# A change to a kernel

A Trainium2 kernel in raw Bass. Each change is traced through the code before it is run; then its result is given, and at the end why.

## The inputs

From the reference program:

~~~python
kernel_name = 'mk_seq_preln_d2_jaxref_r8_327f8a'
~~~

The reference program's inputs, by name, type and shape:

~~~text
L0_attn_h: float32 [4, 1024, 128]
L0_attn_W0: float32 [128, 384]
L0_attn_W1: float32 [128, 384]
L0_ffn_router_w: float32 [128, 8]
L0_ffn_router_b: float32 [8]
L0_ffn_W1: float32 [8, 128, 512]
L0_ffn_b1: float32 [8, 512]
L0_ffn_W2: float32 [8, 512, 128]
L0_ffn_b2: float32 [8, 128]
L1_attn_rms1_w: float32 [128]
L1_attn_rms2_w: float32 [128]
L1_attn_in_proj_w: float32 [512, 128]
L1_attn_conv_w: float32 [256, 4]
L1_attn_conv_b: float32 [256]
L1_attn_x_proj_w: float32 [40, 256]
L1_attn_dt_proj_w: float32 [256, 8]
L1_attn_dt_proj_b: float32 [256]
L1_attn_A_log: float32 [256, 16]
L1_attn_D_skip: float32 [256]
L1_attn_out_proj_w: float32 [128, 256]
L1_attn_fc1_w: float32 [256, 128]
L1_attn_fc1_b: float32 [256]
L1_attn_fc2_w: float32 [256, 256]
L1_attn_fc2_b: float32 [256]
L1_attn_fc3_w: float32 [128, 256]
L1_attn_fc3_b: float32 [128]
L1_ffn_wqkv: float32 [2, 128, 1536]
L1_ffn_q_scale: float32 [2, 64]
L1_ffn_k_scale: float32 [2, 64]
L1_ffn_wo: float32 [2, 512, 128]
L1_ffn_ln_g: float32 [2, 128]
L1_ffn_ln_b: float32 [2, 128]
L1_ffn_w1: float32 [2, 128, 682]
L1_ffn_b1: float32 [2, 682]
L1_ffn_w2: float32 [2, 341, 128]
L1_ffn_b2: float32 [2, 128]
~~~

## The kernel

This version passes the check below. Parts that the changes do not touch are left out, as marked.

~~~python
from contextlib import ExitStack
import numpy as np
import concourse.bass as bass
from concourse import mybir
F32 = mybir.dt.float32
BF16 = mybir.dt.bfloat16
U32 = mybir.dt.uint32
ACT = mybir.ActivationFunctionType
ALU = mybir.AluOpType
AX_X = mybir.AxisListType.X
P = 128
SEQS = 4
T = 1024
CH = 512
CHUNKS = T // CH
ALL = SEQS * T
# ... lines 17 to 19 left out
def done(t):
    return t + 1 + PRIME
def freed(t):
    return t - 1 + PRIME
# ... lines 24 to 35 left out
def semaphores(ctx, nc, stage, names):
    made = [nc.alloc_semaphore(f"{stage}_{n}") for n in names.split()]
    ctx.callback(nc.clear_and_free_semaphores, made)
    return made
def load_constants(nc, mem, dram):
    with ExitStack() as ctx:
        (loaded,) = semaphores(ctx, nc, "init", "loaded")
        block = ctx.enter_context(nc.Block())
        @block.sync
        def _(sp):
            n = 0
            for name in ("centre", "mean", "ident"):
                sp.dma_start(mem[name][:], dram[name]).then_inc(loaded, 16)
                n += 16
            sp.wait_ge(loaded, n)
def layer_norm(nc, mem, name, source, into, shifted=False, rms_into=None, loads=(), arriving=None):
# ... lines 52 to 57 left out
    with ExitStack() as ctx:
        def sb(what, shape):
            return ctx.enter_context(nc.sbuf_tensor(f"{name}_{what}", shape, F32))
# ... lines 61 to 65 left out
        bank = [ctx.enter_context(nc.psum_tensor(f"{name}_bank{n}", [P, CH], F32)) for n in range(8)]
        loaded, moved, centred, squared, variance, logged, rooted, through = semaphores(
# ... lines 68 to 70 left out
        if loads:
            @block.sync
            def _(sp):
# ... lines 74 to 78 left out
                for to, of in loads:
                    sp.dma_start(to, of).then_inc(loaded, 16)
                sp.wait_ge(loaded, 16 * len(loads))
                if arriving is not None:
                    for n in arrived:
                        sp.wait_ge(n, 16 * (ALL // CH // AHEAD))
# ... lines 85 to 152 left out
def min_gru(nc, mem, dram):
    x = mem["x"]
    LAYERS = ((0, 0), (1, 2))
    with ExitStack() as ctx:
        def sb(name, shape, dt=F32):
            return ctx.enter_context(nc.sbuf_tensor(f"gru_{name}", shape, dt))
# ... lines 159 to 163 left out
        cand, update, keep, gate, value, scan, mix = (
            sb(name, [P, 2, 2, CH]) for name in "cand update keep gate value scan mix".split())
        bank = [[ctx.enter_context(nc.psum_tensor(f"gru_bank{layer}{g}", [P, CH], F32)) for g in range(3)]
                for layer in range(2)]
# ... lines 168 to 176 left out
        def _(pe):
            prime(pe, "gates")
            def step(b, k, live):
                for layer, lag in LAYERS:
                    if live(lag):
# ... lines 182 to 184 left out
                        pe.wait_ge(s["fed"][layer], freed(t + 1))
                        pe.wait_ge(s["keep"][layer], freed(t + 1))
# ... lines 187 to 192 left out
        def _(act):
            prime(act, "cand update gate keep")
            def step(b, k, live):
                for layer, lag in LAYERS:
                    if live(lag):
                        t = b * 2 + k - lag
                        act.wait_ge(s["gates"][layer], done(t))
                        act.wait_ge(s["h"][layer], freed(t))
# ... lines 201 to 206 left out
        def _(pool):
            prime(pool, "off")
            pool.sem_inc(x_done, PRIME)
            def step(b, k, live):
                if live(3):
                    t = b * 2 + k - 3
                    pool.wait_ge(s["h"][1], done(t))
                    nc.gpsimd.tensor_tensor(x[:, cols(t)], x[:, cols(t)], mix[:, 1, 1 - k], ALU.add
                                            ).then_inc(x_done, 1)
                for layer, lag in LAYERS:
                    if live(lag):
                        t = b * 2 + k - lag
                        pool.wait_ge(s["scan"][layer], done(t))
                        if layer == 0:
                            pool.wait_ge(s["h"][0], freed(t))
                        else:
                            pool.wait_ge(x_done, freed(t))
# ... lines 224 to 227 left out
        def _(dve):
            prime(dve, "low fed value scan gated h")
            def step(b, k, live):
                scanned = [(layer, b * 2 + k - lag) for layer, lag in LAYERS if live(lag)]
                def feed(layer, t):
# ... lines 233 to 236 left out
                    nc.vector.scalar_tensor_tensor(value[:, layer, k], bank[layer][0][:], 0.0, cand[:, layer, k],
                                                   ALU.max, ALU.add).then_inc(s["fed"][layer], 1)
# ... lines 239 to 241 left out
                for layer, t in mixed:
                    dve.wait_ge(s["off"][layer], done(t))
                    dve.wait_ge(s["keep"][layer], done(t))
                    nc.vector.tensor_tensor(mix[:, layer, 1 - k], mix[:, layer, 1 - k], keep[:, layer, 1 - k],
                                            ALU.mult).then_inc(s["gated"][layer], 1)
                for layer, t in mixed:
                    dve.wait_ge(s["gated"][layer], done(t))
                    to = h[1][:, cols(t)] if layer == 0 else mix[:, 1, 1 - k]
                    nc.vector.tensor_tensor(to, mix[:, layer, 1 - k], h[layer][:, cols(t)], ALU.add
# ... lines 251 to 253 left out
                for layer, t in scanned:
                    dve.wait_ge(s["fed"][layer], done(t))
                    dve.wait_ge(s["update"][layer], done(t))
                    nc.vector.tensor_tensor(value[:, layer, k], value[:, layer, k], update[:, layer, k], ALU.mult
                                            ).then_inc(s["value"][layer], 1)
                for layer, t in scanned:
                    dve.wait_ge(s["value"][layer], done(t))
                    dve.wait_ge(s["gate"][layer], done(t))
                    dve.wait_ge(s["off"][layer], freed(t))
                    start = 0.0 if k == 0 else scan[:, layer, 0, CH - 1:CH]
                    if k == 1:
                        dve.wait_ge(s["scan"][layer], freed(t + 1))
                    nc.vector.tensor_tensor_scan(scan[:, layer, k], gate[:, layer, k], value[:, layer, k], start,
                                                 ALU.mult, ALU.add).then_inc(s["scan"][layer], 1)
            steps(dve, step, CHUNKS, 3)
MOE = ("experts_ready cleared_tile cleared logits biased best "
       "same preferred first chosen turned rows "
       "ranked totals totals_copied running ahead further blocks ends base based slot own_slot slots expert_no clipped "
       "block_expert scattered spare owned emptied loaded0 loaded1 columns_turned columns picked up act down out stored0 stored1 "
       "back added")
E = 8
PARTS = 4
TOKEN_TILES = ALL // P
GROUP = 4
PAIRS = -(-(TOKEN_TILES + E - 1) // (2 * GROUP))
BLOCKS = PAIRS * 2 * GROUP
ROW = P + 1
def experts(nc, mem, dram):
    x, mean, ident = mem["x"], mem["mean"], mem["ident"]
    with ExitStack() as ctx:
        def sb(name, shape, dt=F32):
            return ctx.enter_context(nc.sbuf_tensor(f"moe_{name}", shape, dt))
        normed = sb("normed", [P, ALL])
        router = sb("router", [P, E])
        router_b = sb("router_b", [P, E])
        order = sb("order", [P, E])
        before = sb("before", [P, P])
        index = sb("index", [P, BLOCKS])
        going = sb("going", [P, E * TOKEN_TILES])
# ... lines 293 to 299 stand in the diff
        layer_norm(nc, mem, "moe_norm", x, normed, loads=[
            (router[:], dram["router_w"]), (router_b[:], dram["router_b"].partition_broadcast(P)),
            (order[:], dram["order"].partition_broadcast(P)), (before[:], dram["before"]),
            (numbers[:], dram["numbers"]),
# ... lines 304 to 310 stand in the diff
        rows = sb("rows", [P, TOKEN_TILES, ROW])
        total = sb("total", [P, E, TOKEN_TILES])
        running = sb("running", [P, E, TOKEN_TILES])
        ahead = sb("ahead", [P, E, TOKEN_TILES])
        further = sb("further", [P, E, TOKEN_TILES])
        blocks = sb("blocks", [P, E])
        ends = sb("ends", [P, E])
        base = sb("base", [P, E])
        own_slot = sb("own_slot", [P, TOKEN_TILES])
        slots = sb("slots", [P, TOKEN_TILES], U32)
        passed = sb("passed", [1, BLOCKS, E])
        expert_no = sb("expert_no", [1, BLOCKS])
        block_expert = sb("block_expert", [1, BLOCKS], U32)
        slot_rows = sb("slot_rows", [P, 2, GROUP, ROW])
        columns = sb("columns", [P, 2, GROUP * P])
# ... lines 326 to 332 stand in the diff
        from_experts = nc.dram_tensor("moe_from_experts", (ALL + BLOCKS * P, P), F32, kind="Internal").ap()
        bank = [ctx.enter_context(nc.psum_tensor(f"moe_bank{n}", [P, CH], F32)) for n in range(8)]
        s = dict(zip(MOE.split(), semaphores(ctx, nc, "moe", MOE)))
        loaded, stored = (s["loaded0"], s["loaded1"]), (s["stored0"], s["stored1"])
        (expert_weights,) = semaphores(ctx, nc, "moe", "expert_weights")
        returned = semaphores(ctx, nc, "moe", " ".join(f"returned{n}" for n in range(2 * SEQS)))
        block = ctx.enter_context(nc.Block())
        def group_of(scratch, n):
            return scratch[n * GROUP * P:(n + 1) * GROUP * P].rearrange("(j p) d -> p j d", p=P)
        @block.sync
        def _(sp):
# ... lines 344 to 350 stand in the diff
                            dram["moe_w2"][e].rearrange("(c p) n -> p c n", p=P))]
            for to, of in loads:
                sp.dma_start(to, of).then_inc(expert_weights, 16)
            sp.wait_ge(expert_weights, 16 * len(loads))
            sp.sem_inc(s["experts_ready"], 1)
            sp.wait_ge(s["scattered"], 16 * TOKEN_TILES)
            for n in range(2 * PAIRS):
                if n >= 2:
                    sp.wait_ge(s["columns_turned"], n - 1 + PRIME)
                    sp.wait_ge(s["owned"], n - 1)
                sp.dma_start(slot_rows[:, n % 2], group_of(to_experts, n)).then_inc(loaded[n % 2], 16)
            for n in range(2):
                sp.wait_ge(stored[n], 16 * GROUP * PAIRS)
            for t in range(2 * SEQS):
                sp.dma_start(rows[:, 4 * t:4 * t + 4, 0:P],
                             from_experts[t * CH:(t + 1) * CH].rearrange("(j p) d -> p j d", p=P)
# ... lines 367 to 370 left out
        def _(pe):
            for name in "logits turned columns_turned up down".split():
                pe.sem_inc(s[name], PRIME)
            for t in range(2 * SEQS):
                k = t % 2
                if t >= 2:
                    pe.wait_ge(s["biased"], freed(t))
# ... lines 378 to 381 left out
                if t >= 2:
                    pe.wait_ge(s["rows"], freed(t))
# ... lines 384 to 387 left out
            pe.wait_ge(s["chosen"], done(2 * SEQS - 1))
            everyone = chosen[:].rearrange("p t e -> p (t e)")
# ... lines 390 to 394 left out
            with pe.Fori(0, PAIRS) as b:
                for g in range(2):
                    n = b * 2 + g
                    pe.wait_ge(loaded[g], b * 16 + 16)
                    pe.wait_ge(s["columns"], freed(n))
                    for j in range(GROUP):
                        last = nc.tensor.transpose(bank[g][:, j * P:(j + 1) * P], slot_rows[:, g, j, 0:P], ident[:])
                    last.then_inc(s["columns_turned"], 1)
                for m in range(2 * GROUP + 1):
                    if m < 2 * GROUP:
                        i = b * 2 * GROUP + m
                        g, j = divmod(m, GROUP)
                        if j == 0:
                            pe.wait_ge(s["columns"], done(b * 2 + g))
                        pe.wait_ge(s["picked"], done(i))
                        pe.wait_ge(s["act"], freed(i))
                        for c in range(PARTS):
                            last = nc.tensor.matmul(bank[2 + m % 2][:, c * P:(c + 1) * P],
                                                    w1_now[:, m % 4, c * P:(c + 1) * P],
                                                    columns[:, g, j * P:(j + 1) * P], start=True, stop=True)
                        last.then_inc(s["up"], 1)
                    if m >= 1:
                        i = b * 2 * GROUP + m - 1
                        g, j = divmod(m - 1, GROUP)
                        if j == 0:
                            pe.wait_ge(s["out"], freed(b * 2 + g))
# ... lines 421 to 430 stand in the diff
                    pe.wait_ge(s["added"], t - 1)
                for j in range(4):
                    last = nc.tensor.transpose(bank[6 + t % 2][:, j * P:(j + 1) * P], rows[:, 4 * t + j, 0:P],
                                               ident[:])
# ... lines 435 to 449 stand in the diff
                for m in range(2 * GROUP):
                    i = b * 2 * GROUP + m
                    act.wait_ge(s["up"], done(i))
                    act.wait_ge(s["down"], freed(i))
                    for c in range(PARTS):
# ... lines 455 to 463 stand in the diff
            pool.wait_ge(s["slots"], 1)
            pool.wait_ge(s["cleared"], 16 * 2 * PAIRS)
            pool.wait_ge(s["rows"], done(2 * SEQS - 1))
            for n in range(TOKEN_TILES):
                nc.gpsimd.indirect_dma_start(to_experts, bass.IndirectOffsetOnAxis(slots[:, n:n + 1], 0),
                                             rows[:, n], None).then_inc(s["scattered"], 16)
            pool.wait_ge(s["scattered"], 16 * TOKEN_TILES)
            for n in range(BLOCKS):
                g, j = divmod(n, GROUP)
                if j == 0:
                    pool.wait_ge(s["owned"], g + 1)
                    pool.wait_ge(s["out"], g + 1 + PRIME)
                nc.gpsimd.indirect_dma_start(from_experts, bass.IndirectOffsetOnAxis(owners[:, n:n + 1], 0),
                                             out_rows[:, g % 2, j], None).then_inc(stored[g % 2], 16)
                if j == GROUP - 1 and g >= 1:
                    pool.wait_ge(stored[(g - 1) % 2], 16 * GROUP * ((g - 1) // 2 + 1))
                    pool.sem_inc(s["emptied"], 1)
            for n in range(2):
# ... lines 482 to 490 stand in the diff
            nc.vector.tensor_copy(rows[:, :, P], numbers[:, 0:TOKEN_TILES])
            nc.vector.tensor_scalar(slots_before[:], index[:], float(P), None, ALU.mult)
            with dve.Fori(0, SEQS) as b:
                for k in range(2):
                    t = b * 2 + k
                    dve.wait_ge(s["logits"], done(t))
                    dve.wait_ge(s["chosen"], freed(t))
                    nc.vector.tensor_tensor(logits[:, k], bank[4 + k][:, 0:4 * E].rearrange("p (j e) -> p j e", e=E),
                                            router_b[:].unsqueeze(1).broadcast_to([P, 4, E]), ALU.add
                                            ).then_inc(s["biased"], 1)
                for k in range(2):
                    t = b * 2 + k
                    dve.wait_ge(s["biased"], done(t))
                    nc.vector.tensor_reduce(best[:, k], logits[:, k], AX_X, ALU.max).then_inc(s["best"], 1)
                for k in range(2):
                    t = b * 2 + k
                    dve.wait_ge(s["best"], done(t))
                    nc.vector.tensor_tensor(logits[:, k], logits[:, k], best[:, k].unsqueeze(2).broadcast_to([P, 4, E]),
                                            ALU.is_equal).then_inc(s["same"], 1)
                for k in range(2):
                    t = b * 2 + k
                    dve.wait_ge(s["same"], done(t))
                    nc.vector.tensor_tensor(logits[:, k], logits[:, k],
                                            order[:].unsqueeze(1).broadcast_to([P, 4, E]), ALU.mult
                                            ).then_inc(s["preferred"], 1)
                for k in range(2):
                    t = b * 2 + k
                    dve.wait_ge(s["preferred"], done(t))
                    nc.vector.tensor_reduce(best[:, k], logits[:, k], AX_X, ALU.max).then_inc(s["first"], 1)
                for k in range(2):
                    t = b * 2 + k
                    dve.wait_ge(s["first"], done(t))
                    nc.vector.tensor_tensor(chosen[:, bass.ds(t * 4, 4)], logits[:, k],
                                            best[:, k].unsqueeze(2).broadcast_to([P, 4, E]), ALU.is_equal
                                            ).then_inc(s["chosen"], 1)
                for k in range(2):
                    t = b * 2 + k
                    dve.wait_ge(s["turned"], done(t))
                    nc.vector.tensor_scalar(rows[:, bass.ds(t * 4, 4), 0:P],
                                            bank[6 + k][:].rearrange("p (j d) -> p j d", j=4), 1.0, None, ALU.mult
                                            ).then_inc(s["rows"], 1)
# ... lines 532 to 538 left out
            nc.vector.tensor_tensor_scan(flat(running), going[:], flat(total), 0.0, ALU.mult, ALU.add
# ... lines 540 to 546 left out
            nc.vector.tensor_reduce(blocks[:], further[:], AX_X, ALU.add).then_inc(s["blocks"], 1)
            dve.wait_ge(s["blocks"], 1)
            nc.vector.tensor_tensor_scan(ends[:], going[:, 1:1 + E], blocks[:], 0.0, ALU.mult, ALU.add
# ... lines 550 to 554 left out
            nc.vector.tensor_tensor(ahead[:], ahead[:], base[:].unsqueeze(2).broadcast_to([P, E, TOKEN_TILES]),
                                    ALU.add).then_inc(s["based"], 1)
            dve.wait_ge(s["based"], 1)
            dve.wait_ge(s["ranked"], 1)
            nc.vector.scalar_tensor_tensor(ahead[:], ahead[:], float(P), by_expert(bank[0][:, 0:TOKEN_TILES * E]),
                                           ALU.mult, ALU.add).then_inc(s["slot"], 1)
            dve.wait_ge(s["slot"], 1)
            nc.vector.tensor_tensor(ahead[:], ahead[:], chosen[:].rearrange("p t e -> p e t"), ALU.mult
                                    ).then_inc(s["slot"], 1)
            dve.wait_ge(s["slot"], 2)
            nc.vector.tensor_reduce(own_slot[:], ahead[:].rearrange("p e t -> p t e"), AX_X, ALU.add
                                    ).then_inc(s["own_slot"], 1)
            dve.wait_ge(s["own_slot"], 1)
            nc.vector.tensor_copy(slots[:], own_slot[:]).then_inc(s["slots"], 1)
            nc.vector.tensor_tensor(passed[:], index[0:1].unsqueeze(2).broadcast_to([1, BLOCKS, E]),
                                    ends[0:1].unsqueeze(1).broadcast_to([1, BLOCKS, E]), ALU.is_ge
                                    ).then_inc(s["expert_no"], 1)
            dve.wait_ge(s["expert_no"], 1)
            nc.vector.tensor_reduce(expert_no[:], passed[:], AX_X, ALU.add).then_inc(s["expert_no"], 1)
            dve.wait_ge(s["expert_no"], 2)
            nc.vector.tensor_scalar(expert_no[:], expert_no[:], float(E - 1), None, ALU.min
                                    ).then_inc(s["clipped"], 1)
            dve.wait_ge(s["clipped"], 1)
# ... lines 578 to 603 stand in the diff
                                        ALU.add).then_inc(s["added"], 1)
SSM = ("folded zeroed decay decay_ready uz raw tap z conv0 conv1 "
       "conv u dbc dt_low hi rest1 mid rest2 parts dtraw size small over dtlog dt")
SCAN = ("dtu b c b_all c_all da0 da1 dbu state0 state1 carried seen seen_apart y gated out branch "
        "weights fc3 fc1_folded squared power logged rstd normed joined up hidden0 half hidden1 down x "
        "centred spread_squared variance spread_logged rooted ready operands")
STATES = 16
CHUNK_STEPS = STATES
ALL_STEPS = 2 * SEQS * STATES
POST = STATES + 4
LAST_STEP = POST + (2 * SEQS - 1) * STATES + 15
APART = (3, 7, 11, 15)
def up_to(n, each=1):
    return (n + 1) * each
def apart_through(i):
    return i // STATES * len(APART) + sum(n <= i % STATES for n in APART)
# ... lines 620 to 623 left out
def home(ctx, nc):
    return {name: ctx.enter_context(nc.sbuf_tensor(f"home_{name}", [P, 2, ALL], F32)) for name in ("dt", "u", "z")}
def mamba(nc, mem, dram):
# ... lines 627 to 630 left out
    with ExitStack() as ctx:
        def sb(name, shape, dt=F32):
            return ctx.enter_context(nc.sbuf_tensor(f"ssm_{name}", shape, dt))
# ... lines 634 to 639 left out
        pick = sb("pick", [P, 2 * STATES, P], BF16)
# ... lines 641 to 648 left out
        layer_norm(nc, mem, "ssm_norm", mem["x"], branch, rms_into=x0, loads=[(in_w, dram["in_w"])] + [(to[:], dram[name]) for to, name in (
            (dbc_w, "dbc_w"), (out_w, "out_w"), (pick, "pick"), (rms_w, "rms1"),
            (conv_w, "conv_w"), (conv_b, "conv_b"), (dt_b, "dt_b"), (skip, "skip"), (a_log, "a_log"))]
            + [(dt_w[32:40], dram["dt_w"])])
# ... lines 653 to 657 left out
        parts = sb("parts", [P, ALL], BF16)
# ... lines 659 to 671 left out
        bank = [ctx.enter_context(nc.psum_tensor(f"ssm_bank{n}", [P, CH], F32)) for n in range(8)]
        s = dict(zip(SSM.split(), semaphores(ctx, nc, "ssm", SSM)))
        r = dict(zip(SCAN.split(), semaphores(ctx, nc, "scan", SCAN)))
        block = ctx.enter_context(nc.Block())
        def posted(i, at):
            t, phase = divmod(i - POST - at, STATES)
# ... lines 678 to 681 left out
        def _(sp):
            for to, name in ((fc1, "fc1"), (fc2, "fc2"), (rms2, "rms2"), (mlp_b, "mlp_b")):
                sp.dma_start(to[:], dram[name]).then_inc(r["weights"], 16)
            sp.wait_ge(s["dbc"], done(2 * SEQS - 1))
            sp.dma_start(fc3[:], dram["fc3"]).then_inc(r["fc3"], 16)
# ... lines 687 to 689 left out
            loads = attend_loads(mem, dram, 0) + attend_loads(mem, dram, 1)
            for to, of in loads:
                sp.dma_start(to, of).then_inc(r["operands"], 16)
            sp.wait_ge(r["operands"], 16 * len(loads))
        @block.tensor
        def _(pe):
# ... lines 696 to 698 left out
            with pe.Fori(0, SEQS) as b:
                for k in range(2):
                    t = b * 2 + k
                    pe.wait_ge(s["z"], freed(t))
# ... lines 703 to 708 left out
            with pe.Fori(0, SEQS) as b:
                for k in range(2):
                    t = b * 2 + k
                    pe.wait_ge(s["rest1"], freed(t))
# ... lines 713 to 716 left out
                for k in range(2):
                    t = b * 2 + k
                    pe.wait_ge(s["dt_low"], done(t))
                    pe.wait_ge(s["over"], freed(t))
# ... lines 721 to 726 left out
            for i in range(LAST_STEP + 1):
# ... lines 728 to 774 left out
                if t is not None:
# ... lines 776 to 779 left out
                    for m, to in enumerate((W0, W1)):
                        nc.tensor.matmul(bank[to][:], fc1[:, m], chunk_of(dt[:, 0], t), start=True, stop=True
                                         ).then_inc(r["up"], 1)
# ... lines 783 to 791 left out
                if t is not None:
# ... lines 793 to 798 left out
                    last.then_inc(r["down"], 1)
# ... lines 800 to 810 left out
        def _(act):
# ... lines 812 to 817 left out
            def step(b, k, live):
                t = b * 2 + k
                if live(0):
                    act.wait_ge(s["uz"], done(t))
                    act.wait_ge(s["conv"], freed(t))
                    act.wait_ge(s["raw"], freed(t + 1))
# ... lines 824 to 828 left out
                    act.wait_ge(s["u"], freed(t))
# ... lines 830 to 844 left out
            with act.Fori(0, SEQS) as b:
                for k in range(2):
                    t = b * 2 + k
                    act.wait_ge(s["dbc"], done(t))
                    act.wait_ge(s["dtraw"], freed(t))
                    nc.scalar.activation(dt_low[:, k], bank[k][32:64, :], ACT.Copy).then_inc(s["dt_low"], 1)
                    nc.scalar.activation(parts[:, cols(t)], bank[k][:], ACT.Copy).then_inc(s["hi"], 1)
                for k in range(2):
                    t = b * 2 + k
                    act.wait_ge(s["dtraw"], done(t))
                    act.wait_ge(s["dt"], freed(t))
# ... lines 856 to 871 left out
            for i in range(LAST_STEP + 1):
# ... lines 873 to 879 left out
                if real(i):
# ... lines 881 to 883 left out
                    nc.scalar.activation(b_all[:, i % 2], bank[B0][:], ACT.Copy).then_inc(r["b_all"], 1)
                if real(i - 3) and (i - 3) % STATES in APART:
# ... lines 886 to 888 left out
                    nc.scalar.activation(c_all[:], bank[C0][:], ACT.Copy).then_inc(r["c_all"], 1)
# ... lines 890 to 904 left out
                if t is not None:
                    for m, of in enumerate((W0, W1)):
                        act.wait_ge(r["up"], 2 * t + m + 1)
# ... lines 908 to 925 left out
        def _(pool):
# ... lines 927 to 937 left out
            def increments(t):
                if t >= 2:
                    pool.wait_ge(r["dbu"], up_to((t - 1) * STATES - 1))
                nc.gpsimd.tensor_tensor(dtu[:, t % 2], dt[:, :, t * CH:(t + 1) * CH], u[:, :, t * CH:(t + 1) * CH],
                                        ALU.mult).then_inc(r["dtu"], 1)
# ... lines 943 to 971 left out
        def _(dve):
# ... lines 973 to 977 left out
            nc.vector.tensor_scalar(in_w, in_w, rms_w[:, 0:1], None, ALU.mult).then_inc(s["folded"], 1)
            dve.wait_ge(r["weights"], 64)
            nc.vector.tensor_scalar(fc1[:], fc1[:], rms2[:, 0:1], None, ALU.mult).then_inc(r["fc1_folded"], 1)
            dve.wait_ge(s["decay"], 1)
            nc.vector.tensor_scalar(decay[:], decay[:], -1.0, None, ALU.mult).then_inc(s["decay_ready"], 1)
# ... lines 983 to 995 left out
            with dve.Fori(0, SEQS) as b:
                for k in range(2):
# ... lines 998 to 1002 left out
                    nc.vector.tensor_scalar(parts[64:128, cols(t)], rest[64:128, k], 1.0, None, ALU.mult).then_inc(s["mid"], 1)
# ... lines 1004 to 1007 left out
                    nc.vector.tensor_scalar(parts[96:128, cols(t)], rest[96:128, k], 1.0, None, ALU.mult).then_inc(s["parts"], 1)
# ... lines 1009 to 1015 left out
            for i in range(LAST_STEP + 1):
# ... lines 1017 to 1034 left out
                if t is not None:
                    dve.wait_ge(r["down"], up_to(t))
                    dve.wait_ge(r["joined"], up_to(t))
                    nc.vector.scalar_tensor_tensor(chunk_of(x, t), bank[W0][:], mlp_b[:, 4:5], chunk_of(x, t),
                                                   ALU.add, ALU.add).then_inc(r["x"], 1)
# ... lines 1040 to 1061 left out
                if real(j) and j % STATES not in APART:
# ... lines 1063 to 1066 left out
                    nc.vector.tensor_tensor(seen[:, j % 2], state[:, j % RING],
                                            bank[C0][:].unsqueeze(1).broadcast_to([P, 2, CH]),
                                            ALU.mult).then_inc(r["seen"], 1)
HEADS = 8
HEAD = 64
WINDOW = 64
INNER = HEADS * HEAD
TILE = 128
TILES = T // TILE
HID = 341
HID_PARTS = [(0, 128), (128, 128), (256, 85)]
# ... lines 1078 to 1082 left out
LAYER_CHUNKS = ALL // CH
# ... lines 1084 to 1088 left out
TURNED = 3
def attend_operands(ctx, nc, mem):
    def sb(name, shape, dt=F32):
        return ctx.enter_context(nc.sbuf_tensor(f"ffn_{name}", shape, dt))
# ... lines 1093 to 1114 left out
        "b1": sb("b1", [P, LAYERS, 2, PARTS_OF_HID]),
        "b2": sb("b2", [P, LAYERS]),
    }
def attend_loads(mem, dram, layer):
    loads = [(mem["wqkv"][layer], dram["wqkv"][layer]),
# ... lines 1120 to 1126 left out
    for c, (first, size) in enumerate(HID_PARTS):
# ... lines 1128 to 1131 left out
        for to, of in ((0, 32), (32, 0)):
# ... lines 1133 to 1138 left out
def ffn(nc, mem, dram):
    x, branch, ident, centre, mean = (mem[name] for name in ("x", "branch", "ident", "centre", "mean"))
    with ExitStack() as ctx:
        def sb(name, shape, dt=F32):
            return ctx.enter_context(nc.sbuf_tensor(f"at_{name}", shape, dt))
        wqkv, wo, turn, scales, w1, w2, ln_g, ln_b, b1, b2 = (mem[name] for name in (
            "wqkv", "wo", "turn", "scales", "w1", "w2", "ln_g", "ln_b", "b1", "b2"))
        qk, square, prob, qT, pT, oT, hidden, normed = (mem[name] for name in (
# ... lines 1147 to 1171 left out
        s = dict(zip(FFN.split(), semaphores(ctx, nc, "ffn", FFN)))
# ... lines 1173 to 1186 left out
        def _(sp):
# ... lines 1188 to 1193 left out
            for to, name in ((eye16, "eye16"), (mask, "mask")):
                sp.dma_start(to[:], dram[name]).then_inc(s["masks"], 16)
# ... lines 1196 to 1232 left out
        def _(pe):
# ... lines 1234 to 1260 left out
            def up(c, m, p, to):
                first, size = HID_PARTS[p]
# ... lines 1263 to 1265 left out
            def gates(c):
# ... lines 1267 to 1270 left out
                for p in range(PARTS_OF_HID):
                    if p == 2 and c >= 1:
                        pe.wait_ge(s["branch"], up_to(c - 1))
                    up(c, 1, p, GATE_BANK[p]).then_inc(s["gates"], 1)
            def values(c, parts):
                for p in parts:
# ... lines 1277 to 1280 left out
                    up(c, 0, p, VALUE_BANK[p]).then_inc(s["values"], 1)
            def down(c, parts):
# ... lines 1283 to 1287 left out
                if parts[-1] == PARTS_OF_HID - 1:
                    last.then_inc(s["down"], 1)
            for g in range(LAST + 1):
# ... lines 1291 to 1387 left out
                if real(n):
# ... lines 1389 to 1395 left out
                    for pair in range(4):
                        for q, values_of in ((0, v_mix), (1, v)):
                            for odd in range(2):
                                h = 2 * pair + odd
                                to = slice(HEAD * odd, HEAD * odd + HEAD)
# ... lines 1401 to 1413 left out
        def _(act):
# ... lines 1415 to 1422 left out
            def gelus(c):
                if c >= 1:
                    act.wait_ge(s["down"], up_to(c - 1))
                for p, (first, size) in enumerate(HID_PARTS):
                    act.wait_ge(s["gates"], c * PARTS_OF_HID + p + 1)
                    nc.scalar.activation(hidden[0:size, p], glu[GATE_BANK[p]][0:size, :], ACT.Gelu,
                                         bias=b1[0:size, c // LAYER_CHUNKS, 1, p:p + 1]).then_inc(s["gelu"], 1)
# ... lines 1430 to 1434 left out
            for g in range(LAST + 1):
# ... lines 1436 to 1464 left out
                if real(n):
# ... lines 1466 to 1471 left out
                    nc.scalar.activation(rnorm[:, n % 2], log[:, n % 2], ACT.Exp, scale=-0.5,
                                         bias=float(15 * np.log(2.0))).then_inc(s["rnorm"], 1)
# ... lines 1474 to 1476 left out
                if real(g):
# ... lines 1478 to 1487 left out
                    nc.scalar.activation(v[:, g % HELD], one[:], ACT.Copy).then_inc(s["v_copied"], 1)
# ... lines 1489 to 1499 left out
                if real(n):
# ... lines 1501 to 1503 left out
                    nc.scalar.activation(pT[:].rearrange("p h j -> p (h j)"), two[:].rearrange("p a n -> p (a n)"),
                                         ACT.Copy).then_inc(s["pT_copied"], 1)
# ... lines 1506 to 1508 left out
        def _(pool):
            for g in range(LAST + 1):
# ... lines 1511 to 1522 left out
                if real(n):
                    pool.wait_ge(s["added"], up_to(n))
                    pool.wait_ge(s["rnorm"], up_to(n))
                    nc.gpsimd.tensor_tensor(heads, heads,
                                            rnorm[:, n % 2].unsqueeze(2).broadcast_to([P, 2 * HEADS, HEAD]),
                                            ALU.mult).then_inc(s["scaled"], 1)
# ... lines 1529 to 1534 left out
        def _(dve):
            nc.vector.memset(hs[64:128, :, 0:1], 0.0).then_inc(s["edge"], 1)
            nc.vector.memset(hs2[64:128, :, 0:1], 0.0).then_inc(s["edge"], 1)
            def tables(layer):
                for n in range(2):
                    nc.vector.tensor_tensor(turn[layer][:, n], turn[layer][:, n],
                                            scales[:, layer, n].unsqueeze(1).broadcast_to([P, TILES, 2, HEAD]),
                                            ALU.mult).then_inc(s["tables"], 1)
# ... lines 1543 to 1553 left out
            def prods(c, parts):
                for p in parts:
# ... lines 1556 to 1558 left out
                    nc.vector.scalar_tensor_tensor(hidden[0:size, p], glu[VALUE_BANK[p]][0:size, :],
                                                   b1[0:size, c // LAYER_CHUNKS, 0, p:p + 1], hidden[0:size, p],
                                                   ALU.add, ALU.mult).then_inc(s["prod"], 1)
            def leave(c):
                dve.wait_ge(s["down"], up_to(c))
                to = chunk_of(branch, c) if c < LAYER_CHUNKS else chunk_of(x, c)
# ... lines 1565 to 1568 left out
                nc.vector.scalar_tensor_tensor(to, glu[DOWN_BANK][:], b2[:, c // LAYER_CHUNKS:c // LAYER_CHUNKS + 1], to,
                                               ALU.add, ALU.add).then_inc(s["branch"], 1)
            tables(0)
            for g in range(LAST + 1):
                n = g - NORM
                if real(n):
                    dve.wait_ge(s["square"], up_to(n))
                    nc.vector.tensor_reduce(sums[:, n % 2], square[:, n % 2].rearrange("p (h d) -> p h d", d=HEAD),
                                            AX_X, ALU.add).then_inc(s["sums"], 1)
# ... lines 1578 to 1587 left out
                    for m in range(2):
                        of = qk[:, n % 2, m * INNER:(m + 1) * INNER].rearrange("p (h d) -> p h d", d=HEAD)
                        to = direct[:, n % TURNED, m * INNER:(m + 1) * INNER].rearrange("p (h d) -> p h d", d=HEAD)
                        nc.vector.tensor_tensor(
                            to, of, table[:, 0, n % TILES, m:m + 1].broadcast_to([P, HEADS, HEAD]), ALU.mult)
                    for half in range(2):
                        h0, h1 = 32 * half, 32 * (1 - half)
                        for m in range(2):
                            of = qk[:, n % 2, m * INNER:(m + 1) * INNER].rearrange("p (h d) -> p h d", d=HEAD)
                            to = crossed[:, n % 2, m * INNER:(m + 1) * INNER].rearrange("p (h d) -> p h d", d=HEAD)
# ... lines 1598 to 1602 left out
                if real(n):
                    dve.wait_ge(s["prob"], up_to(n))
                    nc.vector.tensor_reduce(total[:, n % 2], prob[:, n % 2], AX_X, ALU.add).then_inc(s["total"], 1)
# ... lines 1606 to 1613 left out
                if c is not None:
# ... lines 1615 to 1617 left out
                    nc.vector.tensor_tensor(at, at, glu[WO_BANK][:], ALU.add).then_inc(s["attended"], 1)
# ... lines 1619 to 1640 left out
def program(nc, dram, out, stages=None):
    dram = {**dram, "out": out}
    with ExitStack() as ctx:
        mem = {name: ctx.enter_context(nc.sbuf_tensor(name, shape, F32)) for name, shape in (
# ... lines 1645 to 1653 left out
def shape_constants():
    eye = np.eye(P, dtype=np.float32)
    mean = np.full((P, P), 1.0 / P, np.float32)
    pick = np.zeros((P, 32, P), np.float32)
    for first in (0, 64, 96):
        pick[first + np.arange(32), np.arange(32)] = 1.0
    query, key = np.arange(TILE)[:, None] % WINDOW, np.arange(TILE)[None, :] % WINDOW
    own = (np.arange(TILE)[:, None] < WINDOW) == (np.arange(TILE)[None, :] < WINDOW)
    masked = np.where(own, key > query, query > key)
    first = masked | ((np.arange(TILE)[:, None] < WINDOW) & (np.arange(TILE)[None, :] >= WINDOW))
    mask = np.where(np.stack([masked, first], 1), np.float32(-1e30), np.float32(0))
    half = np.arange(0, HEAD, 2, dtype=np.float32)
# ... lines 1666 to 1682 left out
def laid_out(i):
# ... lines 1684 to 1688 left out
    for first in (0, 64, 96):
        dbc[:, first:first + 32] = x_proj[:, 8:40]
    fc2 = i["L1_attn_fc2_w"].T
    b1 = np.zeros((2, 2, 3 * P), i["L1_ffn_b1"].dtype)
# ... lines 1693 to 1730 left out
def kernel(**inputs):
# ... lines 1732 to 1737 left out
    dram = {k[3:]: nc.dram_tensor(k, v.shape, mybir.dt.from_np(v.dtype), kind="ExternalInput").ap()
# ... lines 1739 to 1741 left out
    result = run_bass_kernel_spmd(nc, [arrays], core_ids=[0]).results[0]["out_x"]
    return np.ascontiguousarray(np.asarray(result).T).reshape(SEQS, T, P)
~~~

## The check

Each version is built for the chip and then run in the instruction-level simulator with its race detector on. The run must end, and the outputs must be finite and agree with the reference within bounds. A version can fail by a data race, a semaphore race, a deadlock, NaN or inf, wrong values, a read of memory that it has not written, or a refusal by the build. The simulator fills memory that was never written with NaN and refuses most reads of bytes that still belong to an earlier tile. The race detector takes semaphore waits and drains, with what follows from them, as order. Queue order serves between TensorE's matmuls and transposes, except in the row-tile case below; on another engine it does not order a compute instruction's write after an earlier compute instruction's read, whatever the distance. It also counts as data races, when nothing orders them, two engines on one PSUM bank and 32-partition quadrant, reads included; two matmuls from different row tiles of one tiling mode into one bank and quadrant; and two Pool instructions in which different Q7 cores both read or both write the same 16 partitions, the cores being counted from each operand's start partition. A wait on an engine's compute instruction covers its earlier compute instructions. Most reads of SBUF or PSUM bytes last written under another tensor's name are refused, padding included.

## Change 1, to the kernel above

~~~diff
--- before.py
+++ after.py
@@ -293,7 +293,7 @@
         w1 = sb("w1", [P, E, PARTS * P])
         w2 = sb("w2", [P, E, PARTS * P])
         b1 = sb("b1", [P, E, PARTS])
-        b2 = sb("b2", [1, E, P])
+        b2 = sb("b2", [P, E, P])
         numbers = sb("numbers", [P, TOKEN_TILES + 1])
         slots_before = sb("slots_before", [P, BLOCKS])
         spare = sb("spare", [P, 2, GROUP])
@@ -304,7 +304,6 @@
             (index[:], dram["index"].partition_broadcast(P)), (going[:], dram["going"].partition_broadcast(P))])
         owners = sb("owners", [P, BLOCKS], U32)
         empty = sb("empty", [P, GROUP, ROW])
-        ones = sb("ones", [1, P])
         logits = sb("logits", [P, 2, 4, E])
         best = sb("best", [P, 2, 4])
         chosen = sb("chosen", [P, TOKEN_TILES, E])
@@ -326,7 +325,7 @@
         w1_now = sb("w1_now", [P, 4, PARTS * P])
         w2_now = sb("w2_now", [P, 4, PARTS * P])
         b1_now = sb("b1_now", [P, 4, PARTS])
-        b2_now = sb("b2_now", [1, 4, P])
+        b2_now = sb("b2_now", [P, 4, P])
         hidden = sb("hidden", [P, 2, PARTS, P])
         out_rows = sb("out_rows", [P, 2, GROUP, P])
         to_experts = nc.dram_tensor("moe_to_experts", (BLOCKS * P, ROW), F32, kind="Internal").ap()
@@ -344,7 +343,7 @@
             sp.wait_ge(s["cleared_tile"], 1)
             for n in range(2 * PAIRS):
                 sp.dma_start(group_of(to_experts, n), empty[:]).then_inc(s["cleared"], 16)
-            loads = [(b1[:], dram["moe_b1"]), (b2[:], dram["moe_b2"])]
+            loads = [(b1[:], dram["moe_b1"]), (b2[:], dram["moe_b2"].partition_broadcast(P))]
             for e in range(E):
                 loads += [(w1[:, e], dram["moe_w1"][e]),
                            (w2[:, e].rearrange("p (c n) -> p c n", n=P),
@@ -421,10 +420,10 @@
                         pe.wait_ge(s["act"], done(i))
                         to = bank[4 + g][:, j * P:(j + 1) * P]
                         for c in range(PARTS):
-                            nc.tensor.matmul(to, hidden[:, (m - 1) % 2, c], w2_now[:, (m - 1) % 4, c * P:(c + 1) * P],
-                                             start=c == 0, stop=False)
-                        nc.tensor.matmul(to, ones[:], b2_now[:, (m - 1) % 4], start=False, stop=True
-                                         ).then_inc(s["down"], 1)
+                            last = nc.tensor.matmul(to, hidden[:, (m - 1) % 2, c],
+                                                    w2_now[:, (m - 1) % 4, c * P:(c + 1) * P],
+                                                    start=c == 0, stop=c == PARTS - 1)
+                        last.then_inc(s["down"], 1)
             for t in range(2 * SEQS):
                 pe.wait_ge(returned[t], 16)
                 if t >= 2:
@@ -435,15 +434,10 @@
                 last.then_inc(s["back"], 1)
         @block.scalar
         def _(act):
-            for name in "columns act out".split():
+            for name in "columns act".split():
                 act.sem_inc(s[name], PRIME)
             act.preload_act_table_set("gelu_and_others")
             with act.Fori(0, PAIRS) as b:
-                def result(g):
-                    act.wait_ge(s["down"], done(b * 2 * GROUP + g * GROUP + GROUP - 1))
-                    act.wait_ge(s["emptied"], freed(b * 2 + g))
-                    nc.scalar.activation(out_rows[:, g], bank[4 + g][:].rearrange("p (j d) -> p j d", j=GROUP),
-                                         ACT.Copy).then_inc(s["out"], 1)
                 for g in range(2):
                     act.wait_ge(s["columns_turned"], done(b * 2 + g))
                     nc.scalar.activation(columns[:, g], bank[g][:], ACT.Copy).then_inc(s["columns"], 1)
@@ -455,9 +449,6 @@
                         last = nc.scalar.activation(hidden[:, m % 2, c], bank[2 + m % 2][:, c * P:(c + 1) * P],
                                                     ACT.Gelu, bias=b1_now[:, m % 4, c:c + 1])
                     last.then_inc(s["act"], 1)
-                    if m == GROUP + 1:
-                        result(0)
-                result(1)
         @block.gpsimd
         def _(pool):
             pool.sem_inc(s["emptied"], PRIME)
@@ -482,9 +473,8 @@
                 pool.wait_ge(stored[n], 16 * GROUP * PAIRS)
         @block.vector
         def _(dve):
-            for name in "biased best same preferred first chosen rows picked".split():
+            for name in "biased best same preferred first chosen rows picked out".split():
                 dve.sem_inc(s[name], PRIME)
-            nc.vector.memset(ones[:], 1.0)
             nc.vector.memset(empty[:, :, 0:P], 0.0)
             nc.vector.tensor_copy(empty[:, :, P], numbers[:, TOKEN_TILES:].broadcast_to([P, GROUP])
                                   ).then_inc(s["cleared_tile"], 1)
@@ -578,26 +568,49 @@
             nc.vector.tensor_copy(block_expert[:], expert_no[:]).then_inc(s["block_expert"], 1)
             dve.wait_ge(s["block_expert"], 1)
             dve.wait_ge(s["experts_ready"], 1)
-            with dve.Fori(0, PAIRS) as b:
+            def pick(b, m):
+                i = b * 2 * GROUP + m
+                half = m % 4
+                if m % GROUP == 0:
+                    g = m // GROUP
+                    dve.wait_ge(loaded[g], b * 16 + 16)
+                    own = bass.ds(b * 2 * GROUP + m, GROUP)
+                    nc.vector.scalar_tensor_tensor(spare[:, g], slot_rows[:, g, :, P], float(ALL),
+                                                   slots_before[:, own], ALU.is_ge, ALU.mult
+                                                   ).then_inc(s["spare"], 1)
+                    dve.wait_ge(s["spare"], b * 2 + g + 1)
+                    nc.vector.tensor_tensor(owners[:, own], slot_rows[:, g, :, P], spare[:, g], ALU.add
+                                            ).then_inc(s["owned"], 1)
+                dve.wait_ge(s["up"], freed(i))
+                e = dve.value_load(block_expert[0:1, bass.ds(i, 1)], min_val=0, max_val=E - 1)
+                nc.vector.tensor_copy(w1_now[:, half], w1[:, bass.ds(e, 1)])
+                nc.vector.tensor_copy(b1_now[:, half], b1[:, bass.ds(e, 1)])
+                nc.vector.tensor_copy(b2_now[:, half], b2[:, bass.ds(e, 1)])
+                nc.vector.tensor_copy(w2_now[:, half], w2[:, bass.ds(e, 1)]).then_inc(s["picked"], 1)
+            def result(b, m):
+                i = b * 2 * GROUP + m
+                g, j = divmod(m, GROUP)
+                if j == 0:
+                    dve.wait_ge(s["emptied"], freed(b * 2 + g))
+                dve.wait_ge(s["down"], done(i))
+                last = nc.vector.tensor_tensor(out_rows[:, g, j], bank[4 + g][:, j * P:(j + 1) * P], b2_now[:, m % 4],
+                                               ALU.add)
+                if j == GROUP - 1:
+                    last.then_inc(s["out"], 1)
+            BEHIND = 2
+            for m in range(2 * GROUP):
+                pick(0, m)
+                if m >= BEHIND:
+                    result(0, m - BEHIND)
+            with dve.Fori(1, PAIRS) as b:
                 for m in range(2 * GROUP):
-                    i = b * 2 * GROUP + m
-                    half = m % 4
-                    if m % GROUP == 0:
-                        g = m // GROUP
-                        dve.wait_ge(loaded[g], b * 16 + 16)
-                        own = bass.ds(b * 2 * GROUP + m, GROUP)
-                        nc.vector.scalar_tensor_tensor(spare[:, g], slot_rows[:, g, :, P], float(ALL),
-                                                       slots_before[:, own], ALU.is_ge, ALU.mult
-                                                       ).then_inc(s["spare"], 1)
-                        dve.wait_ge(s["spare"], b * 2 + g + 1)
-                        nc.vector.tensor_tensor(owners[:, own], slot_rows[:, g, :, P], spare[:, g], ALU.add
-                                                ).then_inc(s["owned"], 1)
-                    dve.wait_ge(s["up"], freed(i))
-                    e = dve.value_load(block_expert[0:1, bass.ds(i, 1)], min_val=0, max_val=E - 1)
-                    nc.vector.tensor_copy(w1_now[:, half], w1[:, bass.ds(e, 1)])
-                    nc.vector.tensor_copy(b1_now[:, half], b1[:, bass.ds(e, 1)])
-                    nc.vector.tensor_copy(b2_now[:, half], b2[:, bass.ds(e, 1)])
-                    nc.vector.tensor_copy(w2_now[:, half], w2[:, bass.ds(e, 1)]).then_inc(s["picked"], 1)
+                    pick(b, m)
+                    if m >= BEHIND:
+                        result(b, m - BEHIND)
+                    else:
+                        result(b - 1, m - BEHIND + 2 * GROUP)
+            for m in range(2 * GROUP - BEHIND, 2 * GROUP):
+                result(PAIRS - 1, m)
             for t in range(2 * SEQS):
                 dve.wait_ge(s["back"], t + 1)
                 nc.vector.tensor_tensor(x[:, t * CH:(t + 1) * CH], x[:, t * CH:(t + 1) * CH], bank[6 + t % 2][:],
~~~

### Trace

**Step 1. Hunks in order.**
- `b2`: one partition to 128, `[P, E, P]`.
- `ones` tile removed.
- `b2_now`: `[P, 4, P]`.
- Load of `b2` becomes `dram["moe_b2"].partition_broadcast(P)`.
- PE: the bias matmul with `ones` is dropped. The fourth part matmul carries `stop` and the `down` increment. Banks 4 and 5.
- ACT: no `out` prime, and `result(0)`/`result(1)` with their `down` and `emptied` waits are gone.
- DVE: primes `out`, drops the memset of `ones`.
- DVE: the loop body becomes `pick(b, m)`. A new `result(b, m)` reads bank 4+g and `b2_now`, writes `out_rows`, and waits on `emptied` and `down`. It trails by `BEHIND = 2`, with pair 0 and the tail peeled.

**Step 2. Space.** A tile of fewer partitions already reserves its bytes on all 128, so `b2` and `b2_now` do not grow. The removal of `ones` frees 512 bytes. Space closes.

**Step 3. Broadcast load.** Is the shape legal? The destination is `[128, 8, 128]`. The lines that set the shape of `moe_b2` are left out. If it were `(1, E, P)`, the broadcast might carry an extra dimension. Neither the printed lines nor the Trainium skill settle this, so a small doubt stays open. The wait for `experts_ready` before the first pick covers the load, because `expert_weights` is awaited in full first.

**Step 4. Matmul group.** For c = 0 `start` is true and for c = 3 `stop` is true. The starting matmul clears bits of the bank for the quadrants, not data. Earlier blocks j of the same bank are finished by then, so their values stand. Nothing still reads `ones`. Values close.

**Step 5. Operands of the add.** `out_rows[:, g, j]` is `[128, 128]`, as are `bank[4 + g][:, j*P:(j+1)*P]` and `b2_now[:, m % 4]`. One input is in PSUM, the other in SBUF, and the output is SBUF. VectorE may take one PSUM tensor input. Legal. Token rows lie on partitions and the output dimension on columns, so a bias broadcast over partitions is the right quantity.

**Step 6. Counts and progress.** PAIRS = ceil(39/8) = 5, BLOCKS = 40.
- Trip b=0, m=0: pick block 0. m=1: pick block 1. m=2: pick block 2, then `result(0, 0)` waits `down >= done(0)`.
- PE for block 0's down needs up 0, up 1 (picked 1) and act 0. All are available before that wait, so no cycle.
- Middle trip, b=2, m=0: i=16, pick waits `up >= freed(16)`, that is up 14. PE needs picked 14, issued in the previous pair. Then `result(1, 6)` waits down 14. PE issues it after up 15, which needs picked 15, already issued. Good.
- m=1: `result(1, 7)` gives `out` for group 3. In the next pair PE waits `out` at `freed(b*2+g)`: for group 4 this means group 2, whose last result ran at b=1, m=5.
- Last: results 38 and 39 run after the loop. `out` reaches 10 plus PRIME, and Pool's last wait is `g + 1 + PRIME` with g=9. Matches.
- `emptied` for group 9 needs group 7 stored, raised at the end of Pool's g=8, which needs out of group 8 and owned 9. Group 8 results finish before `result(4, 4)` waits. No deadlock.

**Step 7. PSUM bank 4+g between PE and DVE.** Previously ACT read the whole bank only after the fourth block's down, and PE re-entered that bank only past `pe.wait_ge(s["out"], freed(b * 2 + g))`. Now DVE reads block j as soon as `down >= done(i)`. Does anything hold PE off the bank meanwhile? By hand for pair 0:
- DVE at m=2: picked(2) is incremented, then `result(0, 0)` waits down 0 and reads bank 4, columns 0–127, partitions 0–127.
- PE at m=2: waits picked(2) and act freed(2), issues up(2). Then, for block 1 with j=1, there is no `out` wait; it waits `act >= done(1)` and issues four matmuls into `bank[4][:, 128:256]`.

PE's wait on picked(2) is met by an increment issued before `result(0, 0)`. ACT waits on `up` and `down` only. `result(0, 0)` carries no increment at all, since only j == 3 has `then_inc(s["out"], 1)`. So nothing orders the DVE read of bank 4 against PE's writes of block 1 into the same bank and the same four quadrants. Disjoint columns do not help: the Trainium skill's PSUM page gives the collision per bank and 32-partition quadrant, a VectorE read against a TensorE write included. The same holds for j=1 against block 2, j=2 against block 3, and in bank 5. Only the j=3 read is followed by an `out` wait, two groups later. This is a data race.

**Step 8. `b2_now` reuse.** Is the write of slot i%4 held after `result` i-4 has read it? For i=6: `result(0, 2)` reads slot 2 at m=4, after picked(4). At m=6 the copy into slot 2 stands behind `up >= freed(6)`, that is up 4, which rests on picked(4), an increment older than that read. The waits at m=5 are up 3 and down 3; down 3 follows up 4 on PE and again rests on picked(4). The self-wait on `spare` occurs only at m = 0 and 4, before `result(0, 2)`. Unless `value_load` drains the engine, which the Trainium skill does not say, a second race stands: a same-engine write after a read. For m=4 and m=5 the `spare` wait covers results 0 and 1.

**Step 9. `b2_now` write to read.** `result(0, 0)` reads slot 0. It waits down 0, PE waited picked(0), and that increment sits on the `w2_now` copy behind the `b2_now` copy. Closed.

**Step 10. `out_rows` and `w2_now`.** Pool's scatter waits `out` for the group, and the increment on the j=3 add covers the earlier three. Rewriting waits `emptied`, which follows `stored`. `w2_now` slot i%4 was last read by down i-4, which PE issued before up i-2, awaited by `freed(i)`. Both close.

**Step 11. Weighing.** The bank conflict of Step 7 is met first, in pair 0 at blocks 0 and 1, and no wait chain exists on any schedule. The `b2_now` reuse of Step 8 comes later and is less sure. The broadcast shape is the only earlier doubt and looks likely to be fine. The forecast is a data race report, on PSUM bank 4 between the DVE add and the PE down matmuls.

Verdict before the run: it fails with a data race (chance of passing: 4 in 100).

### Result

The version failed with a data race.

~~~text
PsumBankConflict: PSUM bank conflict (core 0): DVE READ(moe_bank4) and the earlier PE WRITE(moe_bank4) both use PSUM bank 4, partitions 0-31, and nothing orders them: the earlier instruction is PE instruction #174 and engine DVE is only synchronized with PE instructions through #166.
Prior Instruction I-1430 :  PE Matmult out=[dt.float32@moe_bank4_set+128:[[512, 128], [1, 128]]] in=[dt.float32@moe_w2_now_set+896:[[2048, 128], [1, 128]], dt.float32@moe_hidden_set+896:[[1024, 128], [1, 128]]] start_tensor_calc=False stop_tensor_calc=True tile_size=(128, 128) tile_position=(0, 0)  update:S[moe_down]++1
Current Instruction I-2140 : DVE TensorTensor wait:S[moe_down]>=3 out=[dt.float32@moe_out_rows_set:[[1024, 128], [1, 128]]] in=[dt.float32@moe_bank4_set:[[512, 128], [1, 128]], dt.float32@moe_b2_now_set:[[512, 128], [1, 128]]] op=AluOpType.add 
~~~

## Trying a fix

Step 7 found this: DVE's `result(0, 0)`, released by `moe_down` >= 3, reads `moe_bank4`; PE #174 is block 1's stop matmul at `+128`, beyond #166, block 0's stop. PE needs a per-block `out` wait in both banks, which also orders Step 8's `b2_now` reuse.

~~~diff
--- before.py
+++ after.py
@@ -416,6 +416,5 @@
                         i = b * 2 * GROUP + m - 1
                         g, j = divmod(m - 1, GROUP)
-                        if j == 0:
-                            pe.wait_ge(s["out"], freed(b * 2 + g))
+                        pe.wait_ge(s["out"], freed(i + 1))
                         pe.wait_ge(s["act"], done(i))
                         to = bank[4 + g][:, j * P:(j + 1) * P]
@@ -464,5 +463,5 @@
                 if j == 0:
                     pool.wait_ge(s["owned"], g + 1)
-                    pool.wait_ge(s["out"], g + 1 + PRIME)
+                    pool.wait_ge(s["out"], done(n + GROUP - 1))
                 nc.gpsimd.indirect_dma_start(from_experts, bass.IndirectOffsetOnAxis(owners[:, n:n + 1], 0),
                                              out_rows[:, g % 2, j], None).then_inc(stored[g % 2], 16)
@@ -596,6 +595,5 @@
                 last = nc.vector.tensor_tensor(out_rows[:, g, j], bank[4 + g][:, j * P:(j + 1) * P], b2_now[:, m % 4],
                                                ALU.add)
-                if j == GROUP - 1:
-                    last.then_inc(s["out"], 1)
+                last.then_inc(s["out"], 1)
             BEHIND = 2
             for m in range(2 * GROUP):
~~~

Before down i, PE now waits for result i-1, so each bank alternates between the engines. Pick i follows result i-3, whose down wait covers result i-4, so the `b2_now` slot is free. Result i-1 comes after pick i+1 and needs only down i-1, with no cycle, also across pairs. `out` ends at 40 + PRIME, Pool's last wait. The hidden shape of `moe_b2` remains a small risk to values. Chance of passing: 88 in 100.

The patched version passed the check.

The run confirms the per-block order on one simulated run; it was not run on a chip. The patch cures the fault and keeps the bias add on DVE. It gives up issuing a down group while the previous block is added, across the banks too. The forecast's "needs only down i-1" is false for a group's first block: `result` also waits `emptied`. The order for `b2_now` was not tested alone.

## Why change 1 failed

The rule is the PSUM page's: a TensorE write and a VectorE read may not overlap in one bank and 32-partition quadrant, disjoint columns included. In the passing kernel, ACT's `result(g)` waited for the fourth block's `down`, and PE re-entered the bank only behind `out`. By that page, a chip is at risk too: overlapping accesses raise `PSUM_COLLISION` and colliding reads return wrong data (not run).

The trace in hindsight. Step 7 decided it. Its "ACT waits on `up` and `down` only" leaves out `columns_turned`, which PE raises for both groups of pair 0 before that pair's first `up`, so the conclusion stands. Step 3 rested on the left-out shape of `moe_b2`; the build accepted the load, and the passing run agreed with the reference. Step 8's possible second fault, a `b2_now` slot rewritten two picks after its read, was not reported and was not run alone, and whether `value_load` orders it stays open. The patched version orders it in any case: before pick i, DVE waits for down i-3, which PE issues only after the `out` of result i-4. For the slot of block 3, rewritten by pick 7, this rests on the new wait at j == 0, which the bank alone would not need. For the last block of a later group, the `emptied` wait of the next result orders the reuse as well, with or without the patch, because Pool raises that count only after its `out` wait for that block's group; Step 8 did not use this.

To carry over. When a PSUM evacuation is cut from once per bank to once per block, check what holds the matmuls for the next block of that bank and quadrants until the read ends; disjoint columns do not separate the two engines.
